# Ring depths of the x0 tile buffer and the one-hot plane buffer in the DLRM tower kernel

A Trainium2 kernel in raw Bass, reviewed for correctness before it was run.

## The reference

~~~python
import numpy as np
import jax
import jax.numpy as jnp
def _softmax(x, axis=-1):
    return jax.nn.softmax(x, axis=axis)
def _gelu(x):
    return jax.nn.gelu(x, approximate=True)
def _silu(x):
    return jax.nn.silu(x)
def _sigmoid(x):
    return jax.nn.sigmoid(x)
def _layernorm(x, axis=-1, eps=1e-05):
    m = jnp.mean(x, axis=axis, keepdims=True)
    v = jnp.var(x, axis=axis, keepdims=True)
    return (x - m) / jnp.sqrt(v + eps)
def _scatter_add(tgt, idx, src, axis=0):
    return tgt.at[idx].add(src)
def _segment_sum(src, seg, n):
    return jax.ops.segment_sum(src, seg, n)
kernel_name = 'mk_dlrm_tower_d1_rec_r8_2d8ee4'
def setup_inputs(seed: int=0):
    np.random.seed(seed)
    _w = jnp.asarray
    def _rec_inputs():
        import jax
        import jax.numpy as jnp
        _tk = jax.random.key(seed)
        dense_ctx = jax.random.normal(jax.random.fold_in(_tk, 190), (2048, 16), jnp.float32)
        ids = jnp.stack([jax.random.randint(jax.random.fold_in(_tk, 200 + f), (2048,), 0, v, jnp.int32) for f, v in enumerate([12500, 1250, 1250, 125000, 1000, 1250, 12500, 1000, 12500, 125000, 1000, 12500, 1250, 1000, 125000, 1000])], axis=1)
        tbl_0 = 0.05 * jax.random.normal(jax.random.fold_in(_tk, 500 + 0), (12500, 16), jnp.float32)
        tbl_1 = 0.05 * jax.random.normal(jax.random.fold_in(_tk, 500 + 1), (1250, 16), jnp.float32)
        tbl_2 = 0.05 * jax.random.normal(jax.random.fold_in(_tk, 500 + 2), (1250, 16), jnp.float32)
        tbl_3 = 0.05 * jax.random.normal(jax.random.fold_in(_tk, 500 + 3), (125000, 16), jnp.float32)
        tbl_4 = 0.05 * jax.random.normal(jax.random.fold_in(_tk, 500 + 4), (1000, 16), jnp.float32)
        tbl_5 = 0.05 * jax.random.normal(jax.random.fold_in(_tk, 500 + 5), (1250, 16), jnp.float32)
        tbl_6 = 0.05 * jax.random.normal(jax.random.fold_in(_tk, 500 + 6), (12500, 16), jnp.float32)
        tbl_7 = 0.05 * jax.random.normal(jax.random.fold_in(_tk, 500 + 7), (1000, 16), jnp.float32)
        tbl_8 = 0.05 * jax.random.normal(jax.random.fold_in(_tk, 500 + 8), (12500, 16), jnp.float32)
        tbl_9 = 0.05 * jax.random.normal(jax.random.fold_in(_tk, 500 + 9), (125000, 16), jnp.float32)
        tbl_10 = 0.05 * jax.random.normal(jax.random.fold_in(_tk, 500 + 10), (1000, 16), jnp.float32)
        tbl_11 = 0.05 * jax.random.normal(jax.random.fold_in(_tk, 500 + 11), (12500, 16), jnp.float32)
        tbl_12 = 0.05 * jax.random.normal(jax.random.fold_in(_tk, 500 + 12), (1250, 16), jnp.float32)
        tbl_13 = 0.05 * jax.random.normal(jax.random.fold_in(_tk, 500 + 13), (1000, 16), jnp.float32)
        tbl_14 = 0.05 * jax.random.normal(jax.random.fold_in(_tk, 500 + 14), (125000, 16), jnp.float32)
        tbl_15 = 0.05 * jax.random.normal(jax.random.fold_in(_tk, 500 + 15), (1000, 16), jnp.float32)
        _rk = jax.random.fold_in(_tk, 7)
        r_x0 = -0.000233584 + 0.999828 * jax.random.normal(jax.random.fold_in(_rk, 101), (2048, 39, 16), jnp.float32)
        W_top1 = 0.0606339 * jax.random.normal(jax.random.fold_in(_tk, 801), (272, 512), jnp.float32)
        W_top2 = 0.0441942 * jax.random.normal(jax.random.fold_in(_tk, 802), (512, 256), jnp.float32)
        W_top3 = 0.0625 * jax.random.normal(jax.random.fold_in(_tk, 803), (256, 1), jnp.float32)
        b_top1 = jnp.zeros((512,), jnp.float32)
        b_top2 = jnp.zeros((256,), jnp.float32)
        return (dense_ctx, ids, tbl_0, tbl_1, tbl_2, tbl_3, tbl_4, tbl_5, tbl_6, tbl_7, tbl_8, tbl_9, tbl_10, tbl_11, tbl_12, tbl_13, tbl_14, tbl_15, r_x0, W_top1, b_top1, W_top2, b_top2, W_top3)
    dense_ctx, ids, tbl_0, tbl_1, tbl_2, tbl_3, tbl_4, tbl_5, tbl_6, tbl_7, tbl_8, tbl_9, tbl_10, tbl_11, tbl_12, tbl_13, tbl_14, tbl_15, r_x0, W_top1, b_top1, W_top2, b_top2, W_top3 = _rec_inputs()
    def _L0_rec_setup():
        import jax, jax.numpy as jnp
        import numpy as np
        B, S, F, D, K = (1024, 16, 39, 16, 16)
        key = jax.random.key(seed)
        k1, k2, k3, k4, k5 = jax.random.split(key, 5)
        xl = jax.random.normal(k1, (B, S, D), dtype=jnp.float32)
        x0 = jax.random.normal(k2, (B, F, D), dtype=jnp.float32)
        w = jnp.broadcast_to(jnp.eye(D, dtype=jnp.float32), (K, D, D)) + 0.02 * jax.random.normal(k3, (K, D, D), dtype=jnp.float32)
        alpha = jnp.ones((S * F, K), dtype=jnp.float32) + 0.02 * jax.random.normal(k4, (S * F, K), dtype=jnp.float32)
        hv = jnp.ones((K, D, 1), dtype=jnp.float32) + 0.02 * jax.random.normal(k5, (K, D, 1), dtype=jnp.float32)
        return {'xl': xl, 'x0': x0, 'w': w, 'alpha': alpha, 'hv': hv}
    _L0_rec_all = _L0_rec_setup()
    _L0_rec_in = {k: v for k, v in _L0_rec_all.items() if k in ('w', 'alpha', 'hv')}
    del _L0_rec_all
    return {'dense_ctx': dense_ctx, 'ids': ids, 'tbl_0': tbl_0, 'tbl_1': tbl_1, 'tbl_2': tbl_2, 'tbl_3': tbl_3, 'tbl_4': tbl_4, 'tbl_5': tbl_5, 'tbl_6': tbl_6, 'tbl_7': tbl_7, 'tbl_8': tbl_8, 'tbl_9': tbl_9, 'tbl_10': tbl_10, 'tbl_11': tbl_11, 'tbl_12': tbl_12, 'tbl_13': tbl_13, 'tbl_14': tbl_14, 'tbl_15': tbl_15, 'r_x0': r_x0, 'W_top1': W_top1, 'b_top1': b_top1, 'W_top2': W_top2, 'b_top2': b_top2, 'W_top3': W_top3, 'L0_rec_w': _L0_rec_in['w'], 'L0_rec_alpha': _L0_rec_in['alpha'], 'L0_rec_hv': _L0_rec_in['hv']}
def reference(dense_ctx, ids, tbl_0, tbl_1, tbl_2, tbl_3, tbl_4, tbl_5, tbl_6, tbl_7, tbl_8, tbl_9, tbl_10, tbl_11, tbl_12, tbl_13, tbl_14, tbl_15, r_x0, W_top1, b_top1, W_top2, b_top2, W_top3, L0_rec_w, L0_rec_alpha, L0_rec_hv):
    import jax
    import jax.numpy as jnp
    def _L0_rec_ref(xl, x0, w, alpha, hv):
        import jax, jax.numpy as jnp
        import numpy as np
        B, S, F, D, K = (1024, 16, 39, 16, 16)
        b, s, d = xl.shape
        f = x0.shape[1]
        A = jnp.repeat(x0, s, axis=1)
        Bm = jnp.repeat(xl, f, axis=2).reshape(b, s * f, d)
        out = jnp.einsum('bnh,bnd,nk,khd,kd->bkh', A, Bm, alpha, w, hv[..., 0])
        return out
    e = jnp.stack([tbl_0[ids[:, 0]], tbl_1[ids[:, 1]], tbl_2[ids[:, 2]], tbl_3[ids[:, 3]], tbl_4[ids[:, 4]], tbl_5[ids[:, 5]], tbl_6[ids[:, 6]], tbl_7[ids[:, 7]], tbl_8[ids[:, 8]], tbl_9[ids[:, 9]], tbl_10[ids[:, 10]], tbl_11[ids[:, 11]], tbl_12[ids[:, 12]], tbl_13[ids[:, 13]], tbl_14[ids[:, 14]], tbl_15[ids[:, 15]]], axis=1)
    z = _L0_rec_ref(e, r_x0, L0_rec_w, L0_rec_alpha, L0_rec_hv)
    z = z.reshape(z.shape[0], -1)
    h = jnp.concatenate([z, dense_ctx], axis=1)
    h = jnp.maximum(h @ W_top1 + b_top1, 0.0)
    h = jnp.maximum(h @ W_top2 + b_top2, 0.0)
    y = h @ W_top3
    return y
_drawn_inputs = setup_inputs
def setup_inputs(seed=0):
    import zlib
    import numpy as np
    out = dict(_drawn_inputs(seed))
    spreads = {'b_top1': (0.0, 0.1), 'b_top2': (0.0, 0.1)}
    factors = {}
    for name, (base, spread) in spreads.items():
        noise = np.random.default_rng([zlib.crc32(name.encode()), seed]).standard_normal(out[name].shape)
        drawn = base * np.exp(spread * noise) if base else spread * noise
        out[name] = jnp.asarray(drawn.astype(out[name].dtype))
    for name, factor in factors.items():
        out[name] = (out[name] * factor).astype(out[name].dtype)
    return out
~~~

## The kernel before

This version passed the check below.

~~~python
from contextlib import ExitStack
import concourse.bass as bass
from concourse import mybir
B, F, S, D, K = 2048, 39, 16, 16, 16
P = 128
HB = 256
NH = B // HB
CH = 2 * HB
NCH = B // CH
UNITS = 2 * ((F + 7) // 8)
BT = CH // P
NT = B // P
FT = (F + 7) // 8
HP = D // 2
QH = HP // 2
CW = 8
ZW = 2 * K
H1, H2 = 512, 256
VOCAB = [12500, 1250, 1250, 125000, 1000, 1250, 12500, 1000, 12500, 125000, 1000, 12500, 1250, 1000, 125000, 1000]
TP = 125
PACKS = [[5, 1, 2, 4], [7, 10, 13, 15]]
HOT = PACKS[0] + PACKS[1]
KT = {f: VOCAB[f] // TP for f in HOT}
KT_AT = {f: sum(KT[g] for g in HOT[:n]) for n, f in enumerate(HOT)}
KT_ALL = sum(KT.values())
PACK_K = [sum(KT[f] for f in pack) for pack in PACKS]
WIDEST = max(len(pack) for pack in PACKS)
SIZES = [(0, 3, 10), (3, 8, 8)]
assert all(KT[f] == size for lo, hi, size in SIZES for f in HOT[lo:hi])
SIZE_OF = {f: n for n, (lo, hi, _) in enumerate(SIZES) for f in HOT[lo:hi]}
UH = FT
FILL_OF = [0, 0, 1, 1, 2]
FILL_UNITS = [[0, 1], [2, 3], [4]]
X_TILES = 3
UNIT_TILE = [0, 0, 1, 1, 2]
LAST_UNIT = [1, 3, 4]
TILE_ROWS = [32, 32, 16]
X_ROWS = sum(TILE_ROWS)
NX = 5
NPROD = 3
NPLANE = 8
Y_TILES, QT = 4, 32
GATHERED = [[f for f in fs if f not in HOT] for fs in ([0, 1, 2, 3, 4, 5, 6], [7, 8, 9, 10, 11, 12, 13], [14, 15])]
FILL_PACK = [max([p for p, pack in enumerate(PACKS) for f in pack if f < top]) for top in (7, 14, 16)]
def _windows():
    found = []
    for ft in range(FT):
        fs = range(8 * ft, min(8 * ft + 8, F))
        found.append(next((base, inner) for base in range(S * D) for inner in range(4, 9)
                          if all(0 <= 256 * f // F - (base + 13 * (f % 8 // 2) + inner * (f % 2))
                                 and (256 * f + 255) // F - (base + 13 * (f % 8 // 2) + inner * (f % 2)) < CW
                                 for f in fs)))
    return found
WINDOWS = _windows()
def window_start(f):
    base, inner = WINDOWS[f // 8]
    return base + 13 * (f % 8 // 2) + inner * (f % 2)
EC = max(window_start(f) for f in range(8 * FT)) + CW
AT_IDENT, AT_H_MASK, AT_K_MASK, AT_ROW = 0, P, 3 * P, 3 * P + K
N_CONSTS = AT_ROW + len(SIZES)
STEPS = UH * NH
BEFORE = -1
PLANES = {BEFORE: [(0, 0, k) for k in range(max(KT[f] for f in PACKS[0]))],
          0: [(0, 1, k) for k in range(max(KT[f] for f in PACKS[1]))]}
for _c in range(1, NCH):
    for _p, _steps in [(0, range(2, 6)), (1, range(5, 9))] if _c == 1 else [(0, range(-1, 4)), (1, range(4, 8))]:
        for _k in range(max(KT[f] for f in PACKS[_p])):
            _at = 2 * UH * (_c - 1) + _steps[_k * len(_steps) // max(KT[f] for f in PACKS[_p])]
            PLANES.setdefault(_at, []).append((_c, _p, _k))
ALL_PLANES = [plane for s in sorted(PLANES) for plane in PLANES[s]]
PLANE_AT = {plane: n for n, plane in enumerate(ALL_PLANES)}
LAST_PLANE = {(c, p): max(k for (d, q, k) in ALL_PLANES if (d, q) == (c, p)) for c in range(NCH) for p in range(2)}
KEEPS = {}
for _s, _planes in sorted(PLANES.items()):
    for _c, _p, _k in _planes:
        if _k == LAST_PLANE[_c, _p] and _s != BEFORE:
            KEEPS.setdefault(_s + 2, []).append((_c, _p))
JOBS = {BEFORE: [("ids", 0, j) for j in range(len(HOT))]}
for _n in range(NH):
    for _t, _job in [(0, ("l1", _n, 0)), (1, ("l1", _n, 1)), (1, ("l1", _n, 2)), (2, ("l1", _n, 3)), (3, ("l2", _n, 0)),
                     (4, ("l2", _n, 1)), (5, ("l3", _n, 0))]:
        JOBS.setdefault(min(UH * (_n + 1) + _t, STEPS), []).append(_job)
for _s in range(STEPS):
    JOBS.get(_s, []).sort(key=lambda job: job[0] != "l3")
ALL_JOBS = [job for s in sorted(JOBS) for job in JOBS[s]]
JOB_AT = {job: n for n, job in enumerate(ALL_JOBS)}
IDS_REL = {}
for _c in range(1, NCH):
    for _j in range(len(HOT)):
        IDS_REL.setdefault(max(2 * UH * (_c - 1) - 6 + _j, 0) if _c > 1 else _j // 4, []).append((_c, _j))
CB = 8
CW1, CX = H1 // CB, B // CB
STACK_X = [0, 0, 0, 1, 1, 1, 2, 2]
def program(nc, t):
    fp32, bf16, fp16, i32 = mybir.dt.float32, mybir.dt.bfloat16, mybir.dt.float16, mybir.dt.int32
    ALU, ACT = mybir.AluOpType, mybir.ActivationFunctionType
    AX = mybir.AxisListType
    ctx = ExitStack()
    with ctx:
        def sb(name, shape, dt):
            return ctx.enter_context(nc.sbuf_tensor(name, shape, dt))
        def sem(name):
            return ctx.enter_context(nc.semaphore(name))
        banks = [ctx.enter_context(nc.psum_tensor(f"bank{n}", [P, 512], fp32)) for n in range(8)]
        win_bank, o_bank, z_bank, t_bank = banks[0:3], banks[3:5], banks[5], banks[6:8]
        consts = sb("consts", [P, N_CONSTS], fp32)
        ident = consts[:, AT_IDENT:AT_IDENT + P]
        h8_mask = consts[:, AT_H_MASK:AT_H_MASK + 2]
        h4_mask = sb("h4_mask", [P, 2], fp32)
        k_mask = consts[:, AT_K_MASK:AT_K_MASK + K]
        alpha = sb("alpha", [P, FT, K], fp32)
        row_of = sb("row_of", [P, len(SIZES)], fp32)
        id8 = sb("id8", [len(HOT), len(HOT)], fp32)
        alpha_r = sb("alpha_r", [P, 2, FT, K], fp32)
        alpha_p = sb("alpha_p", [P, FT, 3, K], bf16)
        w_hv = sb("w_hv", [P, 2, D + 1], fp32)
        v_dk = sb("v_dk", [P, 2, D], fp32)
        v_diag = sb("v_diag", [P, 2, 2 * P], fp32)
        m_w = sb("m_w", [P, UH, 2 * P], fp32)
        table = sb("table", [TP, KT_ALL, D], fp32)
        parts = sb("parts", [TP, KT_ALL, 3, D], bf16)
        ids_all = sb("ids_all", [P, NT, S], i32)
        ids_half = sb("ids_half", [len(HOT), B], fp16)
        pick = sb("pick", [len(HOT), len(HOT)], fp16)
        ids_b = sb("ids_b", [P, 2, len(HOT), CH], fp16)
        onehot = sb("onehot", [TP, NPLANE, WIDEST, CH], bf16)
        e = sb("e", [P, NT, EC], fp32)
        e_cols = sb("e_cols", [P, 2, 2, UH * P], fp32)
        x0 = sb("x0", [P, NX, HP * HB], fp32)
        warm = sb("warm", [P, 2], fp32)
        prod = sb("prod", [P, NPROD, HP * HB], fp32)
        spare = prod[:].rearrange("p a c -> p (a c)")
        n_win = FT * D // 2 * P // 2
        windows_c = spare[:, 0:n_win].bitcast(bf16).rearrange("p (g d c) -> p g d c", g=FT, d=D // 2)
        ab = spare[:, n_win:n_win + FT * P].rearrange("p (g c) -> p g c", g=FT)
        ab_t = spare[:, n_win + FT * P:n_win + 3 * FT * P].rearrange("p (s m) -> p s m", s=2)
        at_rest = n_win + 3 * FT * P
        rest = [spare[0:TP, at_rest + n * max(PACK_K) * D:at_rest + (n + 1) * max(PACK_K) * D].rearrange("p (k d) -> p k d", d=D)
                for n in range(2)]
        assert at_rest + 2 * max(PACK_K) * D <= NPROD * HP * HB
        tower = sb("tower", [P, 10 * HB], fp32)
        h1 = tower[:, 0:4 * HB].rearrange("p (a c) -> p a c", a=H1 // P)
        h2 = tower[:, 4 * HB:6 * HB].rearrange("p (a c) -> p a c", a=H2 // P)
        z_t = tower[:, 6 * HB:10 * HB].rearrange("p (n a c) -> p n a c", n=2, a=2)
        ids_hot = tower[0:len(HOT), 0:B].bitcast(i32)
        w1_ctx = sb("w1_ctx", [P, CW1 + CX], fp32)
        w1_ctx_rest = sb("w1_ctx_rest", [P, 2, CW1 + CX], fp32)
        w1_ctx_p = sb("w1_ctx_p", [P, 3, CW1 + CX], bf16)
        ctx_stack = sb("ctx_stack", [P, B], bf16)
        w1_stack = sb("w1_stack", [P, H1], bf16)
        ctx_low = sb("ctx_low", [D, B], bf16)
        w1_low = sb("w1_low", [D, H1], bf16)
        w1_z = sb("w1_z", [P, 2, H1], fp32)
        w2 = sb("w2", [P, H1 // P, H2], fp32)
        b_w3 = sb("b_w3", [P, (H1 + 2 * H2) // P], fp32)
        b1, b2, w3 = b_w3[:, 0:H1 // P], b_w3[:, H1 // P:(H1 + H2) // P], b_w3[:, (H1 + H2) // P:]
        w3_col = sb("w3_col", [P, H2 // P, QT], fp32)
        y_rows = sb("y_rows", [P, 2, HB // Y_TILES], fp32)
        in_ids = sem("in_ids")
        in_ids_0 = sem("in_ids_0")
        in_ids_hot = sem("in_ids_hot")
        in_row = sem("in_row")
        in_id8 = sem("in_id8")
        ids_stored = sem("ids_stored")
        in_ids_b = [sem(f"in_ids_b_{n}") for n in range(1, NCH)]
        ids_rel = sem("ids_rel")
        w3_cleared = sem("w3_cleared")
        w3_set = sem("w3_set")
        pick_made = sem("pick_made")
        in_h4 = sem("in_h4")
        in_consts = sem("in_consts")
        in_w_hv = sem("in_w_hv")
        in_alpha = sem("in_alpha")
        in_win = sem("in_win")
        in_table = [sem(f"in_table_{p}") for p in range(2)]
        in_tower = sem("in_tower")
        in_b_w3 = sem("in_b_w3")
        in_ctx = sem("in_ctx")
        in_x0 = [sem(f"in_x0_{slot}") for slot in range(NX)]
        gathered = [[sem(f"gathered_{n}_{j}") for j in range(3)] for n in range(NH)]
        ctx_split = sem("ctx_split")
        ctx_rest = sem("ctx_rest")
        ctx_stored = sem("ctx_stored")
        y_stored = [sem(f"y_stored_{n}") for n in range(2)]
        warm_set = sem("warm_set")
        ids_cast = sem("ids_cast")
        padded = sem("padded")
        v_made = sem("v_made")
        v_spread = sem("v_spread")
        alpha_split = sem("alpha_split")
        alpha_rest = sem("alpha_rest")
        table_split = sem("table_split")
        table_rest = sem("table_rest")
        ab_summed = sem("ab_summed")
        ab_kept = sem("ab_kept")
        ab_turned = sem("ab_turned")
        ab_t_kept = sem("ab_t_kept")
        m_summed = sem("m_summed")
        m_kept = sem("m_kept")
        hot_made = sem("hot_made")
        hot_used = sem("hot_used")
        rows_kept = sem("rows_kept")
        e_spread = sem("e_spread")
        win_turned = sem("win_turned")
        prod_made = sem("prod_made")
        z_summed = sem("z_summed")
        z_kept = sem("z_kept")
        t_filled = sem("t_filled")
        t_emptied = sem("t_emptied")
        N_TOWER_LOADS = 2 + 3 + 2 + 2
        block = ctx.enter_context(nc.Block())
        ab_bank, m_bank = [*win_bank, z_bank, z_bank], [win_bank[2], z_bank, win_bank[1]]
        ab_at, ab_t_at, in_bank = [0, 0, 0, 0, P], [P, P, P, 2 * P, 3 * P], [1, 2, 3, 5, 5]
        def fill_at(n, j):
            return 3 * n + j
        def pack_at(c, p):
            return 2 * c + p
        @block.sync
        def _(sp):
            def load_x0(tile):
                n, j = divmod(tile, X_TILES)
                row = n * X_ROWS + sum(TILE_ROWS[:j])
                if tile >= NX:
                    was_n, was_j = divmod(tile - NX, X_TILES)
                    sp.wait_ge(prod_made, was_n * UH + LAST_UNIT[was_j] + 1)
                sp.dma_start(x0[:, tile % NX, :], t["x0"][row:row + TILE_ROWS[j], :].unsqueeze(1).to_broadcast(
                    [TILE_ROWS[j], P // TILE_ROWS[j], HP * HB])).then_inc(in_x0[tile % NX], 16)
            def load_table(p):
                for f in PACKS[p]:
                    sp.dma_start(table[:, KT_AT[f]:KT_AT[f] + KT[f], :].rearrange("r k d -> r (k d)"),
                                 t[f"tbl_{f}"].rearrange("(r k) d -> r (k d)", r=TP)).then_inc(in_table[p], 16)
            ids = t["ids"].rearrange("(t p) f -> p t f", p=P)
            sp.dma_start(ids_all[:, 0:2, :], ids[:, 0:2, :]).then_inc(in_ids_0, 16)
            sp.dma_start(alpha[:], t["alpha"].rearrange("(g p) k -> p g k", p=P)).then_inc(in_alpha, 16)
            sp.dma_start(windows_c, t["windows_c"].bitcast(bf16)).then_inc(in_win, 16)
            load_table(0)
            sp.dma_start(ids_all[:, 2:, :], ids[:, 2:, :]).then_inc(in_ids, 16)
            for tile in range(2):
                load_x0(tile)
            load_table(1)
            for tile in range(2, NX):
                load_x0(tile)
            sp.wait_ge(ids_cast, 2)
            sp.dma_start(t["ids_half"][0:len(HOT), :], ids_half[:]).then_inc(ids_stored, 16)
            sp.dma_start(w1_ctx[:], t["w1_ctx"]).then_inc(in_ctx, 16)
            sp.dma_start(w1_z[:], t["w1_z"].rearrange("(a p) n -> p a n", p=P)).then_inc(in_tower, 16)
            sp.dma_start(b_w3[:], t["b_w3"]).then_inc(in_b_w3, 16)
            sp.dma_start(w2[:], t["w2"].rearrange("(a p) n -> p a n", p=P)).then_inc(in_tower, 16)
            def load_ids(c):
                if c > 1:
                    sp.wait_ge(hot_made, PLANE_AT[c - 2, 1, LAST_PLANE[c - 2, 1]] + 1)
                sp.dma_start(ids_b[:, c % 2, :, :], t["ids_half"][0:len(HOT), c * CH:(c + 1) * CH].unsqueeze(0).to_broadcast(
                    [P, len(HOT), CH])).then_inc(in_ids_b[c - 1], 16)
            def store_ctx_parts():
                sp.wait_ge(ctx_split, 3)
                for part in range(3):
                    sp.dma_start(t["w1_ctx_parts"][part].rearrange("r a c -> (r a) c"), w1_ctx_p[:, part, :]).then_inc(ctx_stored, 16)
            def load_ctx_stacks():
                sp.wait_ge(ctx_stored, 16 * 3)
                for part in range(3):
                    at = [n for n in range(8) if STACK_X[n] == part]
                    rows = t["w1_ctx_parts"][part]
                    sp.dma_start(ctx_stack[at[0] * D:(at[-1] + 1) * D, :].rearrange("p (a c) -> p a c", a=CB),
                                 rows[:, :, CW1:].unsqueeze(0).to_broadcast([len(at), D, CB, CX])).then_inc(in_tower, 16)
                rows = t["w1_ctx_parts"].rearrange("s r a c -> (s r) a c")[:, :, 0:CW1]
                sp.dma_start(w1_stack[0:6 * D, :].rearrange("p (a c) -> p a c", a=CB),
                             rows.unsqueeze(0).to_broadcast([2, 3 * D, CB, CW1])).then_inc(in_tower, 16)
                sp.dma_start(w1_stack[6 * D:, :].rearrange("p (a c) -> p a c", a=CB), rows[0:2 * D]).then_inc(in_tower, 16)
                low = t["w1_ctx_parts"][2]
                sp.dma_start(ctx_low[:].rearrange("p (a c) -> p a c", a=CB), low[:, :, CW1:]).then_inc(in_tower, 16)
                sp.dma_start(w1_low[:].rearrange("p (a c) -> p a c", a=CB), low[:, :, 0:CW1]).then_inc(in_tower, 16)
            def store_y(n):
                sp.wait_ge(t_emptied, JOB_AT["l3", n, 0] + 1)
                sp.dma_start(t["out"][n].rearrange("(q b) -> q b", q=Y_TILES), y_rows[0:P:QT, n % 2, :]).then_inc(y_stored[n % 2], 16)
            sp.wait_ge(ids_stored, 16)
            load_ids(1)
            for tile in range(NX, X_TILES * NH):
                load_x0(tile)
                if tile == NX:
                    store_ctx_parts()
                elif tile == NX + 1:
                    load_ctx_stacks()
                elif tile == 2 * X_TILES + 2:
                    load_ids(2)
                elif tile == 4 * X_TILES + 2:
                    load_ids(3)
                if tile >= 4 * X_TILES and tile % X_TILES == 0:
                    store_y(tile // X_TILES - 4)
            for n in range(NH - 4, NH):
                store_y(n)
            for n in range(2):
                sp.wait_ge(y_stored[n], 16 * NH // 2)
        @block.gpsimd
        def _(pool):
            pool.wait_ge(in_ids_0, 16)
            for n in range(NH):
                if n == 1:
                    pool.wait_ge(in_ids, 16)
                for j in range(3):
                    for f in GATHERED[j]:
                        for tile in range(2 * n, 2 * n + 2):
                            nc.gpsimd.indirect_dma_start(
                                out=e[:, tile, f * D:(f + 1) * D], out_offset=None, in_=t[f"tbl_{f}"][:, :],
                                in_offset=bass.IndirectOffsetOnAxis(ap=ids_all[:, tile, f:f + 1], axis=0)
                            ).then_inc(gathered[n][j], 16)
        @block.vector
        def _(dve):
            def make_plane(c, p, k):
                pack, at = PACKS[p], len(PACKS[0]) * p
                hi = sum(KT[f] > k for f in pack)
                if k == 0 and c == 0:
                    dve.wait_ge(t_emptied, JOB_AT["ids", c, at + len(pack) - 1] + 1)
                elif k == 0:
                    dve.wait_ge(ids_rel, (c - 1) * len(HOT) + at + len(pack))
                n = PLANE_AT[c, p, k]
                if n >= NPLANE:
                    dve.wait_ge(hot_used, n - NPLANE + 1)
                nc.vector.tensor_scalar(onehot[:, n % NPLANE, 0:hi, :], ids_b[0:TP, c % 2, at:at + hi, :],
                                        float(k), None, ALU.is_equal).then_inc(hot_made, 1)
            def keep_rows(c, p):
                dve.wait_ge(hot_used, PLANE_AT[c, p, LAST_PLANE[c, p]] + 1)
                for i, f in enumerate(PACKS[p]):
                    src = o_bank[i // 2][:, i % 2 * BT * 3 * D:(i % 2 + 1) * BT * 3 * D].rearrange("p (b s d) -> p b d s", b=BT, s=3)
                    made = nc.vector.tensor_reduce(e[:, c * BT:(c + 1) * BT, f * D:(f + 1) * D], src, AX.X, ALU.add)
                made.then_inc(rows_kept, 1)
            def split_off(p, n):
                ks = slice(0, PACK_K[0]) if p == 0 else slice(PACK_K[0], KT_ALL)
                src = table[:, ks, :] if n == 0 else rest[0][:, 0:PACK_K[p], :]
                dve.wait_ge(table_split, 3 * p + n + 1)
                nc.vector.tensor_tensor(rest[n][:, 0:PACK_K[p], :], src, parts[:, ks, n, :], ALU.subtract).then_inc(table_rest, 1)
            nc.vector.memset(warm[:], 0.0).then_inc(warm_set, 1)
            nc.vector.memset(e[:, :, S * D:], 0.0).then_inc(padded, 1)
            nc.vector.memset(w3_col[:], 0.0).then_inc(w3_cleared, 1)
            dve.wait_ge(in_id8, 16)
            nc.vector.tensor_copy(pick[:], id8[:]).then_inc(pick_made, 1)
            dve.wait_ge(in_ids_hot, 16)
            nc.vector.tensor_scalar(ids_half[:, 0:CH], ids_hot[:, 0:CH], 2048.0, None, ALU.min).then_inc(ids_cast, 1)
            dve.wait_ge(in_alpha, 16)
            for n in range(3):
                src = alpha[:] if n == 0 else alpha_r[:, n - 1, :, :]
                if n > 0:
                    dve.wait_ge(alpha_rest, n)
                nc.vector.tensor_copy(alpha_p[:, :, n, :], src).then_inc(alpha_split, 1)
                if n < 2:
                    dve.wait_ge(alpha_split, n + 1)
                    nc.vector.tensor_tensor(alpha_r[:, n, :, :], src, alpha_p[:, :, n, :], ALU.subtract).then_inc(alpha_rest, 1)
            nc.vector.tensor_scalar(ids_half[:, CH:], ids_hot[:, CH:], 2048.0, None, ALU.min).then_inc(ids_cast, 1)
            for n, plane in enumerate(PLANES[BEFORE]):
                make_plane(*plane)
                if n == 0:
                    split_off(0, 0)
                elif n == 2:
                    split_off(0, 1)
                elif n == 3:
                    dve.wait_ge(in_consts, 16)
                    dve.wait_ge(v_made, 1)
                    for a in range(2):
                        made = nc.vector.tensor_tensor(
                            v_diag[:, a, :].rearrange("p (g k h) -> p g k h", g=HP, k=K),
                            v_dk[:, a, :].rearrange("p (g h) -> p g h", g=HP).unsqueeze(2).to_broadcast([P, HP, K, 2]),
                            k_mask.unsqueeze(1).unsqueeze(3).to_broadcast([P, HP, K, 2]), ALU.mult)
                    made.then_inc(v_spread, 1)
            split_off(1, 0)
            keep_rows(0, 0)
            split_off(1, 1)
            def multiply(s):
                n, g = divmod(s, UH)
                tile = n * X_TILES + UNIT_TILE[g]
                j = FILL_OF[g]
                dve.wait_ge(in_x0[tile % NX], 16 * (tile // NX + 1))
                dve.wait_ge(win_turned, fill_at(n, j) + 1)
                if s >= NPROD:
                    dve.wait_ge(z_summed, s - NPROD + 1)
                at = FILL_UNITS[j].index(g) * HB
                nc.vector.tensor_tensor(
                    prod[:, s % NPROD, :].rearrange("p (q b) -> p q b", q=HP), x0[:, tile % NX, :].rearrange("p (q b) -> p q b", q=HP),
                    win_bank[j][:, at:at + HB].unsqueeze(1).to_broadcast([P, HP, HB]), ALU.mult).then_inc(prod_made, 1)
            def split_ctx(n):
                dve.wait_ge(ctx_split, n + 1)
                if n == 1:
                    dve.wait_ge(ctx_rest, 1)
                nc.vector.tensor_tensor(w1_ctx_rest[:, n, :], w1_ctx[:] if n == 0 else w1_ctx_rest[:, 0, :],
                                        w1_ctx_p[:, n, :], ALU.subtract).then_inc(ctx_rest, 1)
            for s in range(STEPS):
                for pack in KEEPS.get(s, []):
                    keep_rows(*pack)
                multiply(s)
                for plane in PLANES.get(s, []):
                    make_plane(*plane)
                if s in (2, 3):
                    split_ctx(s - 2)
                elif s == 4:
                    dve.wait_ge(in_b_w3, 16)
                    dve.wait_ge(w3_cleared, 1)
                    nc.vector.tensor_copy(w3_col[:, :, 0:1], w3.unsqueeze(2)).then_inc(w3_set, 1)
        @block.scalar
        def _(act):
            def empty(job):
                kind, n, m = job
                src = t_bank[JOB_AT[job] % 2]
                act.wait_ge(t_filled, JOB_AT[job] + 1)
                if kind == "ids":
                    row = SIZE_OF[HOT[m]]
                    made = nc.scalar.activation(ids_b[0:TP, n % 2, m, :], src[0:TP, :], ACT.Identity, bias=row_of[0:TP, row:row + 1])
                elif kind == "l1":
                    made = nc.scalar.activation(h1[:, m, :], src[:, 0:HB], ACT.Relu, bias=b1[:, m:m + 1])
                elif kind == "l2":
                    made = nc.scalar.activation(h2[:, m, :], src[:, 0:HB], ACT.Relu, bias=b2[:, m:m + 1])
                else:
                    if n >= 2:
                        act.wait_ge(y_stored[n % 2], 16 * (n // 2))
                    made = nc.scalar.copy(y_rows[:, n % 2, :], src[:, 0:HB // Y_TILES])
                made.then_inc(t_emptied, 1)
            def spread_e(n, j):
                act.wait_ge(rows_kept, pack_at(n // 2, FILL_PACK[j]) + 1)
                for i in range(j + 1):
                    act.wait_ge(gathered[n][i], 16 * 2 * len(GATHERED[i]))
                if n >= 2:
                    act.wait_ge(win_turned, fill_at(n - 2, j) + 1)
                if n == 0 and j == 2:
                    act.wait_ge(padded, 1)
                for ft in range(2 * j, min(2 * j + 2, FT)):
                    base, inner = WINDOWS[ft]
                    for lo in range(2):
                        src = bass.AP(e, 2 * n * EC + base + inner * lo, [[NT * EC, P], [EC, 2], [13, 4], [0, 2], [1, CW]])
                        dst = bass.AP(e_cols, n % 2 * 2 * UH * P + ft * P + 2 * CW * lo,
                                      [[4 * UH * P, P], [UH * P, 2], [4 * CW, 4], [CW, 2], [1, CW]])
                        made = nc.scalar.copy(dst, src)
                made.then_inc(e_spread, 1)
            def take_row_off(c, j):
                if j == 0:
                    act.wait_ge(in_ids_b[c - 1], 16)
                ids = ids_b[0:TP, c % 2, j, :]
                row = SIZE_OF[HOT[j]]
                nc.scalar.activation(ids, ids, ACT.Identity, bias=row_of[0:TP, row:row + 1]).then_inc(ids_rel, 1)
            def keep_part(p, n):
                if n == 0:
                    act.wait_ge(in_table[p], 16 * len(PACKS[p]))
                else:
                    act.wait_ge(table_rest, 2 * p + n)
                ks = slice(0, PACK_K[0]) if p == 0 else slice(PACK_K[0], KT_ALL)
                nc.scalar.copy(parts[:, ks, n, :], table[:, ks, :] if n == 0 else rest[n - 1][:, 0:PACK_K[p], :]).then_inc(table_split, 1)
            def split_ctx(n):
                if n == 0:
                    act.wait_ge(in_ctx, 16)
                else:
                    act.wait_ge(ctx_rest, n)
                nc.scalar.copy(w1_ctx_p[:, n, :], w1_ctx[:] if n == 0 else w1_ctx_rest[:, n - 1, :]).then_inc(ctx_split, 1)
            def keep_z(n):
                act.wait_ge(z_summed, UH * (n + 1))
                nc.scalar.copy(z_t[:, n % 2, :, :].rearrange("p a c -> p (a c)"), z_bank[:]).then_inc(z_kept, 1)
            def cut_m(units, bank, mask):
                act.wait_ge(m_summed, units[-1] // 2 + 1)
                for h in range(2):
                    made = nc.scalar.activation(
                        m_w[:, units[0]:units[-1] + 1, :].rearrange("p u (a h) -> p (u a) h", h=2)[:, :, h],
                        bank[:, 0:len(units) * 2 * P].rearrange("p (a h) -> p a h", h=2)[:, :, h], ACT.Copy, scale=mask[:, h:h + 1])
                made.then_inc(m_kept, 1)
            act.dma_start(ids_hot, t["ids_t"][0:len(HOT), :]).then_inc(in_ids_hot, 16)
            act.dma_start(id8[:], t["consts"][0:len(HOT), 0:len(HOT)]).then_inc(in_id8, 16)
            act.dma_start(row_of[:], t["consts"][:, AT_ROW:AT_ROW + len(SIZES)]).then_inc(in_row, 16)
            act.dma_start(w_hv[:], t["w_hv"].rearrange("(a p) h -> p a h", p=P)).then_inc(in_w_hv, 16)
            act.wait_ge(warm_set, 1)
            nc.scalar.activation(warm[:, 1:2], warm[:, 0:1], ACT.Identity)
            act.dma_start(consts[:], t["consts"]).then_inc(in_consts, 16)
            act.dma_start(h4_mask[:], t["consts"][0:P:2, AT_H_MASK:AT_H_MASK + 2].unsqueeze(0).to_broadcast([2, P // 2, 2])).then_inc(in_h4, 16)
            act.wait_ge(in_row, 16)
            for job in JOBS[BEFORE][:len(PACKS[0])]:
                empty(job)
            keep_part(0, 0)
            act.wait_ge(in_w_hv, 16)
            for a in range(2):
                made = nc.scalar.activation(v_dk[:, a, :], w_hv[:, a, 0:D], ACT.Copy, scale=w_hv[:, a, D:D + 1])
            made.then_inc(v_made, 1)
            for job in JOBS[BEFORE][len(PACKS[0]):]:
                empty(job)
            keep_part(0, 1)
            for ft in range(FT):
                act.wait_ge(ab_summed, in_bank[ft])
                nc.scalar.copy(ab[:, ft, :], ab_bank[ft][:, ab_at[ft]:ab_at[ft] + P]).then_inc(ab_kept, 1)
                if ft == 1:
                    keep_part(0, 2)
            for ft in range(FT):
                act.wait_ge(ab_turned, in_bank[ft])
                src = ab_bank[ft][:, ab_t_at[ft]:ab_t_at[ft] + P].rearrange("p (s m c) -> p s m c", s=2, c=CW)
                for a in range(2):
                    made = nc.scalar.copy(ab_t[:, :, ft * P:(ft + 1) * P].rearrange("p s (m h c) -> p s m h c", h=2, c=CW)[:, a],
                                          src[:, a].unsqueeze(2).to_broadcast([P, 8, 2, CW]))
                made.then_inc(ab_t_kept, 1)
            keep_part(1, 0)
            act.wait_ge(in_consts, 16)
            act.wait_ge(in_h4, 16)
            cut_m([0, 1], m_bank[0], h4_mask[:])
            cut_m([2, 3], m_bank[1], h4_mask[:])
            keep_part(1, 1)
            cut_m([4], m_bank[2], h8_mask)
            spread_e(0, 0)
            keep_part(1, 2)
            for s in range(STEPS):
                n, g = divmod(s, UH)
                if s == 0:
                    split_ctx(0)
                if g == 0 and n > 0:
                    keep_z(n - 1)
                if g in (0, 2):
                    spread_e(n, FILL_OF[g + 2])
                elif g == 3 and n + 1 < NH:
                    spread_e(n + 1, 0)
                if s in (1, 2):
                    split_ctx(s)
                if s == UH:
                    act.wait_ge(in_b_w3, 16)
                for job in JOBS.get(s, []):
                    empty(job)
                for field in IDS_REL.get(s, []):
                    take_row_off(*field)
            keep_z(NH - 1)
            for job in JOBS[STEPS]:
                empty(job)
        @block.tensor
        def _(pe):
            def fill_t(job):
                kind, n, m = job
                at = JOB_AT[job]
                out = t_bank[at % 2]
                if at >= 2:
                    pe.wait_ge(t_emptied, at - 1)
                if kind == "ids":
                    pe.wait_ge(ids_cast, 1)
                    made = nc.tensor.matmul(out[0:TP, :], pick[:, m:m + 1].to_broadcast([len(HOT), TP]), ids_half[:, 0:CH], start=True, stop=True)
                elif kind == "l1":
                    x = slice(n * HB, (n + 1) * HB)
                    w = slice(m * P, (m + 1) * P)
                    nc.tensor.matmul(out[:, 0:HB], w1_stack[:, w], ctx_stack[:, x], start=True, stop=False)
                    nc.tensor.matmul(out[:, 0:HB], w1_low[:, w], ctx_low[:, x], start=False, stop=False)
                    if m == 0:
                        pe.wait_ge(z_kept, n + 1)
                    nc.tensor.matmul(out[:, 0:HB], w1_z[:, 0, w], z_t[:, n % 2, 0, :], start=False, stop=False)
                    made = nc.tensor.matmul(out[:, 0:HB], w1_z[:, 1, w], z_t[:, n % 2, 1, :], start=False, stop=True)
                elif kind == "l2":
                    for k in range(H1 // P):
                        if m == 0:
                            pe.wait_ge(t_emptied, JOB_AT["l1", n, k] + 1)
                        made = nc.tensor.matmul(out[:, 0:HB], w2[:, k, m * P:(m + 1) * P], h1[:, k, :], start=k == 0, stop=k == H1 // P - 1)
                else:
                    yw = HB // Y_TILES
                    if n == 0:
                        pe.wait_ge(w3_set, 1)
                    for k in range(H2 // P):
                        pe.wait_ge(t_emptied, JOB_AT["l2", n, k] + 1)
                        for q in range(Y_TILES):
                            made = nc.tensor.matmul(out[q * QT:(q + 1) * QT, 0:yw], w3_col[:, k, :], h2[:, k, q * yw:(q + 1) * yw],
                                                    start=k == 0, stop=k == H2 // P - 1)
                made.then_inc(t_filled, 1)
            def pick_rows(c, p, k):
                pe.wait_ge(hot_made, PLANE_AT[c, p, k] + 1)
                if k == 0 and (c, p) != (0, 0):
                    pe.wait_ge(rows_kept, pack_at(c, p))
                for i, f in enumerate(PACKS[p]):
                    if k >= KT[f]:
                        continue
                    for bt in range(BT):
                        at = (i % 2 * BT + bt) * 3 * D
                        made = nc.tensor.matmul(o_bank[i // 2][:, at:at + 3 * D],
                                                onehot[:, PLANE_AT[c, p, k] % NPLANE, i, bt * P:(bt + 1) * P],
                                                parts[:, KT_AT[f] + k, :, :].rearrange("p s d -> p (s d)"),
                                                start=k == 0 and i % 2 == 0 and bt == 0, stop=k == KT[f] - 1, skip_group_check=True)
                made.then_inc(hot_used, 1)
            def turn_windows(n, j):
                pe.wait_ge(e_spread, fill_at(n, j) + 1)
                if n > 0:
                    pe.wait_ge(prod_made, UH * (n - 1) + FILL_UNITS[j][-1] + 1)
                for i, g in enumerate(FILL_UNITS[j]):
                    for bt in range(2):
                        if j < 2:
                            src = e_cols[:, n % 2, bt, 2 * j * P + i:(2 * j + 2) * P:2]
                        else:
                            src = e_cols[:, n % 2, bt, 4 * P:]
                        made = nc.tensor.transpose(win_bank[j][:, i * HB + bt * P:i * HB + (bt + 1) * P], src, ident)
                made.then_inc(win_turned, 1)
            def contract(s):
                n, g = divmod(s, UH)
                if g == 0 and n > 0:
                    pe.wait_ge(z_kept, n)
                pe.wait_ge(prod_made, s + 1)
                for hp in range(HP):
                    a, q = divmod(hp, QH)
                    made = nc.tensor.matmul(z_bank[q * ZW:(q + 1) * ZW, a * HB:(a + 1) * HB], m_w[:, g, hp * ZW:(hp + 1) * ZW],
                                            prod[:, s % NPROD, hp * HB:(hp + 1) * HB], start=g == 0 and a == 0, stop=g == UH - 1,
                                            skip_group_check=True)
                made.then_inc(z_summed, 1)
            def sum_ab(ft):
                for d in range(D // 2):
                    at = ab_at[ft] + d * K
                    for n in range(3):
                        made = nc.tensor.matmul(ab_bank[ft][:, at:at + K], windows_c[:, ft, d, :], alpha_p[:, ft, n, :],
                                                start=n == 0, stop=n == 2)
                made.then_inc(ab_summed, 1)
            def turn_ab(ft):
                pe.wait_ge(ab_kept, in_bank[ft])
                nc.tensor.transpose(ab_bank[ft][:, ab_t_at[ft]:ab_t_at[ft] + P], ab[:, ft, :], ident).then_inc(ab_turned, 1)
            def sum_m(units, bank):
                for i, g in enumerate(units):
                    for a in range(2):
                        if g < 4:
                            w = ab_t[:, a, g // 2 * 2 * P + g % 2:(g // 2 + 1) * 2 * P:2]
                        else:
                            w = ab_t[:, a, 4 * P:]
                        made = nc.tensor.matmul(bank[:, i * 2 * P:(i + 1) * 2 * P], w, v_diag[:, a, :], start=a == 0, stop=a == 1)
                made.then_inc(m_summed, 1)
            pe.wait_ge(pick_made, 1)
            for job in JOBS[BEFORE]:
                fill_t(job)
            pe.wait_ge(in_win, 16)
            pe.wait_ge(alpha_split, 3)
            for ft in range(FT):
                sum_ab(ft)
            pe.wait_ge(in_consts, 16)
            turn_ab(0)
            turn_ab(1)
            pe.wait_ge(table_split, 3)
            for n, plane in enumerate(PLANES[BEFORE]):
                pick_rows(*plane)
                if n in (1, 2, 3):
                    turn_ab(n + 1)
                elif n == 5:
                    pe.wait_ge(v_spread, 1)
                    pe.wait_ge(ab_t_kept, 5)
                    sum_m([0, 1], m_bank[0])
                elif n == 6:
                    sum_m([2, 3], m_bank[1])
                elif n == 7:
                    sum_m([4], m_bank[2])
            turn_windows(0, 0)
            pe.wait_ge(table_split, 6)
            pe.wait_ge(m_kept, 3)
            for s in range(STEPS):
                n, g = divmod(s, UH)
                if g in (1, 3):
                    turn_windows(n, FILL_OF[g + 1])
                elif g == 4 and n + 1 < NH:
                    turn_windows(n + 1, 0)
                if s > 0:
                    contract(s - 1)
                for plane in PLANES[0] if s == 0 else PLANES.get(s - 1, []) if s > 1 else []:
                    pick_rows(*plane)
                if s == UH:
                    pe.wait_ge(in_tower, 16 * N_TOWER_LOADS)
                for job in JOBS.get(s, []):
                    fill_t(job)
            contract(STEPS - 1)
            for job in JOBS[STEPS]:
                fill_t(job)
def _constants():
    import numpy as np
    part = np.arange(P)
    windows_c = np.zeros((P, FT, D // 2, 2, 8, CW), np.uint16)
    for f in range(F):
        for g in range(256):
            j, d = divmod(g, D)
            windows_c[(f % 8) * 16 + j, f // 8, d // 2, d % 2, f % 8, (256 * f + g) // F - window_start(f)] = 0x3F80
    h_mask = ((part[:, None] // CW) % 2 == np.arange(2 * P)[None, :] % 2).astype(np.float32)
    k_mask = (part[:, None] % K == np.arange(K)[None, :]).astype(np.float32)
    first_row = -part[:, None] * np.array([size for _, _, size in SIZES], np.float32)
    return {"windows_c": windows_c.reshape(P, FT, D // 2, P),
            "consts": np.concatenate([np.eye(P, dtype=np.float32), h_mask, k_mask, first_row], axis=1, dtype=np.float32)}
def kernel(**inputs):
    import numpy as np
    import concourse.bacc as bacc
    from concourse.bass_utils import run_bass_kernel_spmd
    a = {name: np.asarray(value) for name, value in inputs.items()}
    w1 = a["W_top1"]
    x0 = np.concatenate([a["r_x0"], np.zeros((B, 8 * FT - F, D), np.float32)], axis=1)
    x0 = x0.reshape(2 * NCH, HB, FT, 8, HP, 2).transpose(0, 2, 3, 5, 4, 1)
    arrays = _constants()
    arrays.update({f"tbl_{f}": a[f"tbl_{f}"] for f in range(S)})
    arrays.update({
        "ids": a["ids"], "ids_t": a["ids"].T[HOT + [f for f in range(S) if f not in HOT]],
        "x0": x0.reshape(NCH * UNITS * 2 * CW, HP * HB),
        "alpha": np.concatenate([a["L0_rec_alpha"], np.zeros((P * FT - S * F, K), np.float32)]),
        "w_hv": np.concatenate([a["L0_rec_w"].transpose(2, 0, 1), a["L0_rec_hv"].transpose(1, 0, 2)], axis=2)
                .reshape(D // 2, 2, K, D + 1).transpose(1, 0, 2, 3).reshape(D * K, D + 1),
        "w1_z": w1[0:K * D].reshape(K, HP, 2, H1).transpose(1, 0, 2, 3).reshape(K * D, H1),
        "w1_ctx": np.concatenate([w1[K * D:].reshape(P, CW1), a["dense_ctx"].T.reshape(P, CX)], axis=1), "w2": a["W_top2"],
        "b_w3": np.concatenate([a["b_top1"].reshape(H1 // P, P), a["b_top2"].reshape(H2 // P, P),
                                a["W_top3"].reshape(H2 // P, P)]).T,
    })
    arrays = {f"{name}_dram": np.ascontiguousarray(value) for name, value in arrays.items()}
    nc = bacc.Bacc("TRN2", target_bir_lowering=False, num_devices=1)
    t = {name.removesuffix("_dram"): nc.dram_tensor(name, value.shape, mybir.dt.from_np(value.dtype), kind="ExternalInput").ap()
         for name, value in arrays.items()}
    t["ids_half"] = nc.dram_tensor("ids_half_dram", (S, B), mybir.dt.float16).ap()
    t["w1_ctx_parts"] = nc.dram_tensor("w1_ctx_parts_dram", (3, D, CB, CW1 + CX), mybir.dt.bfloat16).ap()
    out = nc.dram_tensor("out_dram", (B, 1), mybir.dt.float32, kind="ExternalOutput").ap()
    t["out"] = out.rearrange("(c b) o -> c (b o)", c=2 * NCH)
    program(nc, t)
    return run_bass_kernel_spmd(nc, [arrays], core_ids=[0]).results[0]["out_dram"]
~~~

## The change

The change moves 8 KiB of SBUF per partition from one ring to another. The x0 ring goes from five slots to four, and the one-hot ring goes from eight planes to ten. With ten planes VectorE can build every plane of the first pack before TensorE has consumed any. The slot indices and semaphore targets of the two rings derive from `NX` and `NPLANE`; the rest of the schedule is left as written.

~~~diff
--- before.py
+++ after.py
@@ -35,11 +35,11 @@
 UNIT_TILE = [0, 0, 1, 1, 2]
 LAST_UNIT = [1, 3, 4]
 TILE_ROWS = [32, 32, 16]
 X_ROWS = sum(TILE_ROWS)
-NX = 5
+NX = 4
 NPROD = 3
-NPLANE = 8
+NPLANE = 10
 Y_TILES, QT = 4, 32
 GATHERED = [[f for f in fs if f not in HOT] for fs in ([0, 1, 2, 3, 4, 5, 6], [7, 8, 9, 10, 11, 12, 13], [14, 15])]
 FILL_PACK = [max([p for p, pack in enumerate(PACKS) for f in pack if f < top]) for top in (7, 14, 16)]
 def _windows():
~~~

## The check

The check is the build for the chip, then a run in the instruction-level simulator with its race detector on. The run must end, and the outputs must be finite and agree with the reference within bounds. The ways it can end:

A. it passes
B. a data race: two accesses to the same memory (SBUF, PSUM or DRAM) that nothing orders, a PSUM bank conflict among them
C. a semaphore race: a wait that different increments can meet, or an increment or clear that is not ordered with a wait and can change what the wait sees
D. deadlock or hang: instructions wait on each other for ever, whether the build finds the cycle, the simulator stops, or the run times out
E. NaN or inf turns up in an output or on the way
F. wrong values: finite, but they differ from the reference by more than the check allows
G. a read of memory that was never written or still holds another tile's data, or an access out of bounds
H. the build refuses the kernel: no space, an operand or instruction that the hardware rules do not allow, or a check of the builder such as low-precision accumulation
I. the chip stops the program with an error

## The review, before the run

**SBUF space.** An `x0` slot is `HP * HB` fp32, which is 8192 bytes per partition. A one-hot plane is 4·512 bf16, which is 4096 bytes. The change gives up 8192 bytes and takes 8192, so the total is unchanged.

**One-hot ring.** `make_plane` waits `hot_used >= n - NPLANE + 1` and both sides index with `% NPLANE`. Planes 0 to 9 now need no wait. `split_off(1, 0)` still waits `table_split >= 4`, and `keep_rows(0, 0)` waits for plane 9 to be used. `prod` also holds the setup scratch, and its first multiplies are still gated by `win_turned`. Safe.

**x0 slots and counts.** A reload waits until the slot's previous tile has been multiplied. The reader waits `in_x0[tile % NX]` at `16 * (tile // NX + 1)`. Only one DMA per slot is in flight, so no data race or ambiguous count appears. Layout and numerics are untouched.

**Order on the SP queue.** This is the place that deserves the least trust. SP is in order, and `load_ids(2)` sits behind `load_x0(8)`, because `tile == 2 * X_TILES + 2` is tested after the load. The number of slots therefore decides when those ids arrive.

- With `NX = 5`, tile 8 replaced tile 3, which is (n=1, j=0). The wait was `prod_made >= 5 + 1 + 1 = 7`.
- With `NX = 4`, tile 8 replaces tile 4, which is (n=1, j=1). The wait is `prod_made >= 5 + 3 + 1 = 9`.

**Who needs those ids.** `IDS_REL` for c=2 starts at step `2 * UH * 1 - 6 + 0 = 4`. At the end of step 4 ScalarE runs `take_row_off(2, 0)`, which waits `in_ids_b[1] >= 16`. Only `load_ids(2)` increments that semaphore.

**Can prod_made reach 9 while ScalarE stands at step 4?** By then `spread_e` has run for (0,0), (0,1), (0,2) at step 2 and (1,0) at step 3, so `e_spread` is 4. `spread_e(1, 1)` belongs to ScalarE step 5.

Steps 5 and 6 use fill (1,0) and x0 tile 3, both available, and they need `z_summed` of only 3 and 4. So `prod_made` reaches 7. That releases tile 7, which replaces tile 3 and wants 7.

`multiply(7)` has g=2 and j=1 and waits `win_turned >= fill_at(1, 1) + 1 = 5`. `turn_windows(1, 1)` needs `e_spread >= 5`, which does not come. TensorE is in fact already held at step 5, where `l1` for n=0 waits `z_kept >= 1`. `keep_z(0)` is also ScalarE step 5.

**The cycle.**
- ScalarE waits for `in_ids_b[1]`.
- SP, ahead of the DMA that would raise it, waits for `prod_made >= 9`.
- VectorE is stuck at 7, waiting for `win_turned >= 5`.
- TensorE waits for `keep_z(0)`, and after that would need `spread_e(1, 1)`, both from ScalarE.

No other queue raises any of these semaphores. The old target of 7 was exactly what ScalarE step 3 allows, so the previous version had no slack here.

The same pattern repeats for c=3. `load_ids(3)` is behind tile 14, whose wait moves from 17 to 19, while ScalarE wants those ids at step 14 and only 17 is reachable.

**Other SP waits.**
- `store_ctx_parts` now follows tile 4. It needs `ctx_split` 3, hence VectorE step 3, which uses only tiles 0 and 1.
- `load_ctx_stacks` follows tile 5, which wants `prod_made >= 4`. All nine `in_tower` loads are issued before TensorE's step 5 needs them.
- `store_y(0)` follows tile 12 and needs a job at step 10. It would be fine if reached.

**Before the stall.** Nothing new is read unwritten. PSUM use is unchanged, and no output is produced before the stop.

A 2%, B 1%, C 1%, D 94%, E 0.3%, F 0.5%, G 0.5%, H 0.5%, I 0.2%

Forecast: D.

## The result

The version deadlocked.

~~~text
DeadlockException: Deadlock detected!
simulate(): machine quiescent with 19 timeline(s) still parked — deadlock:
  core 0 I-1037: parked on SemWait { wait: SyncWait { sync_type: semaphore, id: 107, ant_name: Some("in_ids_b_2"), wait_mode: sem_ge_imm, wait_value: Some(16), wait_reg: None }, receive_overhead_ns: 8 }
  core 0 I-1039: parked on DeviceAcquire { device: Engine { engine: Activation, component: WAIT_STAGE }, role: OTHER, parts: DeviceParts { mask: 65535, mode: 0 } }
  core 0 I-1042: parked on DeviceAcquire { device: Engine { engine: Activation, component: WAIT_STAGE }, role: OTHER, parts: DeviceParts { mask: 65535, mode: 0 } }
  core 0 I-2012: parked on DeviceAcquire { device: Engine { engine: PE, component: WAIT_STAGE }, role: OTHER, parts: DeviceParts { mask: 65535, mode: 0 } }
  core 0 I-2012: parked on SemWait { wait: SyncWait { sync_type: semaphore, id: 178, ant_name: Some("z_kept"), wait_mode: sem_ge_imm, wait_value: Some(1), wait_reg: None }, receive_overhead_ns: 29 }
  core 0 I-2013: parked on DeviceAcquire { device: Engine { engine: PE, component: WAIT_STAGE }, role: OTHER, parts: DeviceParts { mask: 65535, mode: 0 } }
  core 0 I-2015: parked on DeviceAcquire { device: Engine { engine: PE, component: WAIT_STAGE }, role: OTHER, parts: DeviceParts { mask: 65535, mode: 0 } }
  core 0 I-3582: parked on SemWait { wait: SyncWait { sync_type: semaphore, id: 96, ant_name: Some("barrier_Pool_Activation_PE_DVE_SP_gather"), wait_mode: sem_ge_imm, wait_value: Some(4), wait_reg: None }, receive_overhead_ns: 8 }
  core 0 I-672: parked on SemWait { wait: SyncWait { sync_type: semaphore, id: 172, ant_name: Some("hot_used"), wait_mode: sem_ge_imm, wait_value: Some(28), wait_reg: None }, receive_overhead_ns: 7 }
  core 0 I-673: parked on DeviceAcquire { device: Engine { engine: DVE, component: WAIT_STAGE }, role: OTHER, parts: DeviceParts { mask: 65535, mode: 0 } }
  core 0 I-674: parked on DeviceAcquire { device: Engine { engine: DVE, component: WAIT_STAGE }, role: OTHER, parts: DeviceParts { mask: 65535, mode: 0 } }
  core 0 I-675: parked on DeviceAcquire { device: Engine { engine: DVE, component: WAIT_STAGE }, role: OTHER, parts: DeviceParts { mask: 65535, mode: 0 } }
  core 0 I-678: parked on DeviceAcquire { device: Engine { engine: DVE, component: WAIT_STAGE }, role: OTHER, parts: DeviceParts { mask: 65535, mode: 0 } }
  core 0 I-97: parked on SemWait { wait: SyncWait { sync_type: semaphore, id: 176, ant_name: Some("prod_made"), wait_mode: sem_ge_imm, wait_value: Some(9), wait_reg: None }, receive_overhead_ns: 0 }
[cut]
~~~

## The repair

A later version passed the same check. Against the failing version:

~~~diff
--- before.py
+++ after.py
@@ -280,9 +280,9 @@
                     store_ctx_parts()
                 elif tile == NX + 1:
                     load_ctx_stacks()
-                elif tile == 2 * X_TILES + 2:
+                elif tile == NX + 2:
                     load_ids(2)
-                elif tile == 4 * X_TILES + 2:
+                elif tile == 10:
                     load_ids(3)
                 if tile >= 4 * X_TILES and tile % X_TILES == 0:
                     store_y(tile // X_TILES - 4)
~~~

## Why

**The fault.** `NX = 4` moves a wait on the SP queue that stands ahead of an ids load. The placement of that load, `elif tile == 2 * X_TILES + 2:` followed by `load_ids(2)`, stayed at tile 8.

`load_x0` waits for the multiply that last uses tile − NX.
- With five slots, tile 8 replaces tile 3, which is (n=1, j=0). The target is 5 + 1 + 1 = 7.
- With four slots, it replaces tile 4, which is (n=1, j=1). The target is 5 + 3 + 1 = 9.

The message shows a wait for `prod_made` at 9. TensorE also waits on `prod_made`, but it is parked on `z_kept`, so this wait is SP's. Tiles 7 and 9 would ask for 7 and 10, so it is tile 8's.

**Code order on each engine.**
- SP: `load_x0(8)`, then `load_ids(2)`, the only raiser of `in_ids_b_2`.
- ScalarE: `take_row_off(2, 0)` ends step 4, since 2·5·1 − 6 + 0 = 4. `keep_z(0)` and `spread_e(1, 1)` follow in step 5.
- TensorE, step 5: `contract(4)`, then the planes of step 4, then the first `l1` job, which waits `z_kept` ≥ 1. The planes of step 5 are consumed only in step 6.
- VectorE, step 7: `keep_rows(1, 0)`, then `multiply(7)`.

**Plane arithmetic.** Planes 0 to 9 are built before the loop and 10 to 17 at step 0. Steps 2, 3 and 4 make planes 18–20, 21–22 and 23–25. Step 5 makes 26–29, of which 27 is the last of (c=1, p=0).

`KEEPS` therefore puts `keep_rows(1, 0)` at step 5 + 2 = 7, waiting `hot_used` ≥ 28. This is the `hot_used` 28 in the message. `make_plane` would ask for 28 only for plane 37, made at step 9 after `prod_made` is already past 9.

TensorE has consumed planes 0 to 25, so `hot_used` stands at 26. VectorE has finished multiplies 0 to 6, so `prod_made` stands at 7.

**The cycle.** ScalarE waits for SP's `load_ids(2)`. SP waits for VectorE's `multiply(8)`. VectorE waits for TensorE to consume planes 26 and 27. TensorE waits for ScalarE's `keep_z(0)`. All four waits appear in the message.

**The repair.** `elif tile == NX + 2:` places `load_ids(2)` after tile 6, whose wait is tile 2's: `prod_made` ≥ 5. The latest thing `multiply(4)` needs from ScalarE is `e_spread` 3, raised in step 2. The load's own wait, `hot_made` ≥ 18, is met in step 0. The ids now leave SP without anything from beyond ScalarE's step 4, so by the code this line cures the deadlock shown.

`elif tile == 10:` does the same for `load_ids(3)`. Behind tile 14 the target was 15 + 3 + 1 = 19. ScalarE wants those ids at step 14, when by the code only 17 multiplies can be done. Behind tile 10 the target is 12. By this count the line is needed too, but no run has the first line without it (not run).

Neither line alters the ring-depth constants. `NPLANE = 10` has no part in the fault: the `hot_used` 28 comes from `keep_rows`, which does not use `NPLANE`.

**Not settled.** The message is cut. Placing `load_ids(2)` behind tile 7, with target 7, should also be reachable by the count (not run).

## On a chip

By the code, the chip would hang as well: the cycle is made of semaphore counts and in-order streams and does not depend on timing. The Trainium skill's "Debugging Trainium Hangs" names an unsatisfiable set of semaphore waits as a cause of hangs, with the execute failing on its timeout; no run on a chip is shown.

## The review in hindsight

The forecast was right. The deciding step was to turn the slot count into SP wait targets ("tile 8 replaces tile 4 … `prod_made >= 5 + 3 + 1 = 9`"), and then ask how far `prod_made` can climb while ScalarE stands at step 4. The waits for ScalarE, SP and TensorE match the message exactly, and 7 is the ceiling.

One link was wrong. The review says VectorE is "stuck at 7, waiting for `win_turned >= 5`". The message shows `hot_used` ≥ 28. The review went straight to `multiply(7)` and did not check what VectorE issues before it in that step: `for pack in KEEPS.get(s, []): keep_rows(*pack)` stands ahead of `multiply(s)`.

The last plane of (1, 0) is made at step 5, so `KEEPS` holds that pack at step 7. TensorE consumes that plane only at its step 6, beyond the `z_kept` wait. The `win_turned` wait would have blocked next for the same ScalarE reason, so the conclusion stands.

## What to carry to other kernels

When a ring depth changes, recompute every wait target derived from it, then look at what is queued behind those waits on the same in-order queue. A load pinned to a fixed trip number can end up behind a wait that needs the load's own consumer to advance. For each such load, compare the count the wait asks for with the highest count reachable while the consumer stands still, and place the load behind a wait that stays within that ceiling. Writing its place as an offset from the ring depth keeps the target fixed when the depth changes, but does not by itself put it under the ceiling. Check the load's own waits at the new place too.
